# A change to a kernel

A Trainium2 kernel in raw Bass for eight cores. Each change is traced through the code before it is run; then its result is given, and at the end why.

## The inputs

From the reference program:

~~~python
kernel_name = 'mk_prb_d1_jaxref_1024_64761f'
def setup_inputs(seed: int = 0):
    np.random.seed(seed)
    _w = jnp.asarray
    def _L0_attn_setup():
        import jax, jax.numpy as jnp
        import numpy as np
        key = jax.random.key(seed)
        ks = jax.random.split(key, 5)
        B, T, D = (4, 4096, 1024)
        x = jax.random.normal(ks[0], (B, T, D), dtype=jnp.float32)
        Wqkv = jax.random.normal(ks[1], (D, 3 * D), dtype=jnp.float32) * D ** (-0.5)
        bqkv = jax.random.normal(ks[2], (3 * D,), dtype=jnp.float32) * 0.02
        Wout = jax.random.normal(ks[3], (D, D), dtype=jnp.float32) * D ** (-0.5)
        bout = jax.random.normal(ks[4], (D,), dtype=jnp.float32) * 0.02
        return {'x': x, 'Wqkv': Wqkv, 'bqkv': bqkv, 'Wout': Wout, 'bout': bout}
    _L0_attn_in = _L0_attn_setup()
    def _L0_ffn_setup():
        import jax, jax.numpy as jnp
        import numpy as np
        D_IN, D_HID = (1024, 4096)
        def _ternary(key, shape):
            return jax.random.randint(key, shape, -1, 2).astype(jnp.float32)
        def _tlin(x, w, s):
            return jnp.einsum('bsi,oi->bso', x, w) * s
        key = jax.random.key(seed)
        ks = jax.random.split(key, 12)
        inv = lambda fan: 1.0 / np.sqrt(fan).astype(np.float32)
        return {'x': jax.random.normal(ks[0], (4, 2048, D_IN), dtype=jnp.float32), 'w1_w': _ternary(ks[1], (D_HID, D_IN)), 'w1_s': jax.random.uniform(ks[2], (D_HID,), dtype=jnp.float32) * inv(D_IN), 'w2_w': _ternary(ks[3], (D_HID, D_IN)), 'w2_s': jax.random.uniform(ks[4], (D_HID,), dtype=jnp.float32) * inv(D_IN), 'h1_w': _ternary(ks[5], (D_HID, D_HID)), 'h1_s': jax.random.uniform(ks[6], (D_HID,), dtype=jnp.float32) * inv(D_HID), 'h2_w': _ternary(ks[7], (D_HID, D_HID)), 'h2_s': jax.random.uniform(ks[8], (D_HID,), dtype=jnp.float32) * inv(D_HID), 'w3_w': _ternary(ks[9], (D_IN, D_HID)), 'w3_s': jax.random.uniform(ks[10], (D_IN,), dtype=jnp.float32) * inv(D_HID)}
    _L0_ffn_in = _L0_ffn_setup()
    _d = {
        "L0_attn_x": _L0_attn_in["x"],
        "L0_attn_Wqkv": _L0_attn_in["Wqkv"],
        "L0_attn_bqkv": _L0_attn_in["bqkv"],
        "L0_attn_Wout": _L0_attn_in["Wout"],
        "L0_attn_bout": _L0_attn_in["bout"],
        "L0_ffn_w1_w": _L0_ffn_in["w1_w"],
        "L0_ffn_w1_s": _L0_ffn_in["w1_s"],
        "L0_ffn_w2_w": _L0_ffn_in["w2_w"],
        "L0_ffn_w2_s": _L0_ffn_in["w2_s"],
        "L0_ffn_h1_w": _L0_ffn_in["h1_w"],
        "L0_ffn_h1_s": _L0_ffn_in["h1_s"],
        "L0_ffn_h2_w": _L0_ffn_in["h2_w"],
        "L0_ffn_h2_s": _L0_ffn_in["h2_s"],
        "L0_ffn_w3_w": _L0_ffn_in["w3_w"],
        "L0_ffn_w3_s": _L0_ffn_in["w3_s"],
    }
    _x0 = _d["L0_attn_x"]
    _d["L0_attn_x"] = jax.random.normal(jax.random.fold_in(jax.random.key(seed), 1), (4, 4096, 1024), dtype=_x0.dtype)
    del _x0
    return _d
~~~

## The kernel

This version passes the check below. Parts that the changes do not touch are left out, as marked.

~~~python
import numpy as np
import ml_dtypes
import concourse.bass as bass
import concourse.mybir as mybir
from concourse.bass_utils import run_bass_kernel_spmd
from contextlib import ExitStack
F32 = mybir.dt.float32
BF16 = mybir.dt.bfloat16
F16 = mybir.dt.float16
AF = mybir.ActivationFunctionType
ALU = mybir.AluOpType
B, T, D, H = 4, 4096, 1024, 4096
NCORES = 8
TT = 1024
DC = D // 128
# ... lines 16 to 22 left out
MSCALE = 0.0625
# ... lines 24 to 28 left out
NG = 36
OPERAND = [
# ... lines 31 to 39 left out
class Ring:
    def __init__(self):
        self.items = []
        self.at = {}
    def add(self, key):
        self.at[key] = len(self.items)
# ... lines 46 to 65 left out
    place, before, last = {}, {}, {}
    def use(key, *banks):
        place[key] = banks
        before[key] = []
# ... lines 70 to 101 left out
def build_program():
# ... lines 103 to 116 left out
    out_h = nc.dram_tensor("out_fm", [D, T // 2], F32, kind="ExternalOutput").ap()
    part_h = nc.dram_tensor("part_fm", [D, T // 2], F32).ap()
    xn1_h = nc.dram_tensor("xn1", [128, DC * TT], F16).ap()
    RING = ring_order()
    PLACE, BEFORE = psum_order()
    with ExitStack() as ctx:
        en = ctx.enter_context
        cst = en(nc.sbuf_tensor("cst", [128, 168], F32))
# ... lines 125 to 129 left out
        tb = en(nc.sbuf_tensor("tb", [128, 512], F32))
        tu = en(nc.sbuf_tensor("tu", [128, 512], F32))
        ps = en(nc.psum_tensor("ps", [128, 4096], F32))
        BK, BV, BO, S1C, S2C, H1C, H2C, S3C = 8, 16, 24, 32, 64, 96, 128, 160
        def block(b, lo=0, n=8192):
            return blk[:, b * 8192 + lo:b * 8192 + lo + n]
        def chunk(b, c, n=1):
            return block(b, c * 512, n * 512)
        def f32_at(b, lo, n):
            return block(b, lo // 2, 2 * n).bitcast(F32)
        def at(lo, n):
            return blk[:, lo:lo + n]
        ones_b, ones_f, eye = ones_sb[:, 0:128].bitcast(BF16), ones_sb[:, 128:256], ones_sb[:, 256:384]
        xt = [at(g * ROWLEN, ROWLEN) for g in range(NCH)]
        xt_ones = at(0, NCH * ROWLEN).rearrange("p (g e) -> p g e", g=NCH)[:, :, D:ROWLEN]
        wk = [at(33024 + kc * 1024, 1024) for kc in range(DC)]
        xs = [at(lo, 2048).bitcast(F32) for lo in (33024, 35072, 37120, 39168, 51456, 53504, 65552, 67600)]
        xT = [at(lo, 1024) for lo in (45856, 46880, 47904, 48928, 69648, 70672)]
        kt = [at(57344 + u * 2052, 2052) for u in range(4)]
        mixed = [block(10, i * 1024, 1024) for i in range(DC)]
        mixed_bias, mix_buf = at(51456, 1024), [at(52480, 1024), at(53504, 1024)]
        unread = at(49952, 1026).bitcast(BF16)[:, 0:1025]
        kp = [at(51456 + j * 1024, 1024).bitcast(BF16) for j in range(3)]
        kp_odd = tu[:, :].bitcast(BF16)
        rq_b = at(54528, 2048).bitcast(F32)
        small = at(56576, 512).bitcast(F32)
        mv, rstd, nmr, nsq, root = (small[:, lo:lo + n] for lo, n in ((0, 64), (64, 32), (96, 32), (128, 32), (160, 32)))
        bn = [small[:, 192 + 12 * j:204 + 12 * j] for j in range(2)]
        rsum, bias_sq = small[:, 216:217], small[:, 217:218]
        rsum_h = at(57088, 2)[:, 0:1]
        mrow = {}
        lo = 41216
        for i in range(DC):
            mrow[i] = at(lo, row_width(i))
            lo += row_width(i) + 1
        pbuf = [[at(45856 + (2 * j + n) * 1024, 1024) for n in range(2)] for j in range(2)]
# ... lines 166 to 169 left out
        temps = {"a": (ta[:, :], tb[:, :], tu[:, :]),
                 "b": tuple(at(51456 + j * 1024, 1024).bitcast(F32) for j in range(3))}
        x_sums = [block(4), block(10)]
        pt = [f32_at(1, j * 2048, 512) for j in range(8)]
        ot = [f32_at(3, j * 2048, 512) for j in range(8)]
        def sil(t, q):
            lo = 6144 + (11, 12, 21, 22).index(q) * 512
            return x_sums[t][:, lo:lo + 512]
# ... lines 178 to 180 left out
            return x_sums[t][:, (n - 2) * 2048:(n - 1) * 2048].rearrange("p (c t) -> p c t", c=4)
        def rows(buf, c, n=TT):
            return buf[:, c * n:(c + 1) * n]
        def slot(pos, n=2048):
            return ring[:, (pos % NR) * 2048:(pos % NR) * 2048 + n]
        def area(key):
            banks = PLACE[key]
            return ps[:, banks[0] * 512:(banks[-1] + 1) * 512]
        def halves(key):
            return [ps[:, b * 512:(b + 1) * 512] for b in PLACE[key]]
        def bank(k, G):
            n = {1: 0, 2: 0, 6: 1, 7: 1, 4: 1}.get(k, 2 + G % 2)
            return ps[:, n * 512:(n + 1) * 512]
        def sem(name):
            return en(nc.semaphore(name))
        s_ini, s_one = sem("s_ini"), sem("s_one")
        s_x = [sem(f"s_x{j}") for j in range(NXS)]
        s_kt = [sem(f"s_kt{u}") for u in range(4)]
        s_wk = sem("s_wk")
        s_tp, s_G, s_ev, s_U, s_kq, s_bb = sem("s_tp"), sem("s_G"), sem("s_ev"), sem("s_U"), sem("s_kq"), sem("s_bb")
        s_form = sem("s_form")
        s_Bk, s_Bv, s_B, s_kb = sem("s_Bk"), sem("s_Bv"), sem("s_B"), sem("s_kb")
        s_fill = sem("s_fill")
        s_w = [sem(f"s_w{j}") for j in range(NR)]
        s_xo = [sem(f"s_xo{j}") for j in range(4)]
        s_po = [sem(f"s_po{j}") for j in range(4)]
        s_save = sem("s_save")
        s_load = sem("s_load")
        s_pt = [sem(f"s_pt{j}") for j in range(8)]
        s_ot = [sem(f"s_ot{j}") for j in range(8)]
        s_nrm, s_wo, s_row, s_Y, s_Z, s_kv = sem("s_nrm"), sem("s_wo"), sem("s_row"), sem("s_Y"), sem("s_Z"), sem("s_kv")
        s_mm = {kind: sem("s_mm_" + kind) for kind in ("k", "q")}
        s_W = {k: sem(f"s_W{k}") for k in range(1, 8)}
        s_first, s_u2, s_U3 = sem("s_first"), sem("s_u2"), sem("s_U3")
        s_d = {q: sem(f"s_d{q}") for q in (11, 12, 22)}
        s_sil = {q: sem(f"s_sil{q}") for q in (11, 12, 21, 22)}
        s_h = {q: sem(f"s_h{q}") for q in (11, 12, 21, 22)}
        s_ws, s_xT, s_wot = sem("s_ws"), sem("s_xT"), sem("s_wot")
        s_P = {k: sem(f"s_P{k}") for k in range(1, 8)}
        s_take, s_sqq, s_xt, s_mrow = sem("s_take"), sem("s_sqq"), sem("s_xt"), sem("s_mrow")
        s_vln, s_rstd, s_kln, s_root = sem("s_vln"), sem("s_rstd"), sem("s_kln"), sem("s_root")
        s_qln, s_rq = sem("s_qln"), sem("s_rq")
        s_a = sem("s_a")
        s_g = {q: sem(f"s_g{q}") for q in (11, 12, 21, 22)}
        s_bn, s_ag, s_nmr, s_xr, s_kp = (sem(n) for n in ("s_bn", "s_ag", "s_nmr", "s_xr", "s_kp"))
        s_rs, s_rsh, s_py, s_pz, s_p = sem("s_rs"), sem("s_rsh"), sem("s_py"), sem("s_pz"), sem("s_p")
        s_diag, s_kvc = sem("s_diag"), sem("s_kvc")
        s_qs, s_qk, s_add = sem("s_qs"), sem("s_qk"), sem("s_add")
        s_S = {n: sem(f"s_S{n}") for n in range(1, 5)}
        s_T = {n: sem(f"s_T{n}") for n in range(1, 5)}
        s_b, s_u3, s_c22, s_c21, s_c12 = sem("s_b"), sem("s_u3"), sem("s_c22"), sem("s_c21"), sem("s_c12")
        s_y = {q: sem(f"s_y{q}") for q in (11, 12, 21, 22)}
        def own_tile(g):
            return xn_buf[g // 8 % 2].rearrange("p (c t) -> p c t", c=DC)[:, :, g % 8 * 128:(g % 8 + 1) * 128]
        def group_of(t, layer, j):
            return t * NG + LAYER_BASE[layer] + j
        def where(G):
            t, g = divmod(G, NG)
            layer = 0 if g < 16 else 1 if g < 32 else 2
            return t, layer, g - LAYER_BASE[layer]
        def result_count(G):
            t, layer, j = where(G)
            return t * 32 + LAYER_BASE[layer] + j + 1
        def y_count(G):
            t, layer, j = where(G)
            return t * 4 + j + 1
        def t_count(t, layer, q):
            return t * 12 + layer * 4 + q + 1
        def taken(key):
# ... lines 250 to 262 left out
            if kind == "Y" and n == 0:
                return s_p, KV_ORDER.index(0) + 1
            if kind in ("Y", "Z"):
                return s_py if kind == "Y" else s_pz, [j for j in KV_ORDER if j].index(n) + 1
            return s_diag, 1
        def unit_count(t, u):
            return t * 16 + u + 1
# ... lines 270 to 273 left out
        def ring_done(pos):
            kind, i, n = RING.items[pos]
# ... lines 276 to 283 left out
            if kind == "A11":
# ... lines 285 to 288 left out
        for pos, (kind, _, _) in enumerate(RING.items):
# ... lines 290 to 292 left out
        def landed(eng, key):
            pos = RING.at[key]
            eng.wait_ge(s_w[pos % NR], fills[pos])
            return slot(pos)
        def weight_source(kind, i, n):
# ... lines 298 to 303 left out
            quarter = ("A11", "A21", "A22", "A12").index(kind)
            layer, j = where(n)[1:]
            return (h1, h2, w3)[layer][j * 4 + quarter, :, :]
        def pool_program(po):
# ... lines 308 to 310 left out
            def load(key):
                pos = RING.at[key]
                po.dma_start(out=slot(pos), in_=weight_source(*key)).then_inc(s_w[pos % NR], 16)
            for pos, (kind, i, n) in enumerate(RING.items):
# ... lines 315 to 322 left out
                if (kind, i, n) == ("w1", 0, 0):
                    po.wait_ge(s_xt, NCH)
                    for u in range(4):
                        po.dma_start(out=at(33024 + u * 2048, 2048), in_=wqkv[4 + u, :, :]).then_inc(s_wk, 16)
# ... lines 327 to 330 left out
                if pos >= NR:
                    po.wait_ge(*ring_done(pos - NR))
                    if RING.items[pos - NR][0] == "S1":
                        po.wait_ge(s_S[2], ring_done(pos - NR)[1])
                load((kind, i, n))
        def out_rows(j, q):
            return j + (4 if q in (21, 22) else 0)
        Y = [(t, j, q) for t in range(2) for j in range(4) for q in (11, 22, 21, 12)]
        Y_AT = {key: n for n, key in enumerate(Y)}
        def y_place(t, j, q):
            r, col = out_rows(j, q), t * TT + (512 if q in (12, 22) else 0)
            return slice(r * 128, (r + 1) * 128), slice(col, col + 512)
        def sp_program(sp):
            def load_tokens(g):
                sp.dma_start(out=xs[g % NXS], in_=xt_hbm[g * 128:(g + 1) * 128, :]).then_inc(s_x[g % NXS], 16)
            for g in range(NXS):
                if g in (2, 3, 4):
                    sp.wait_ge(s_kt[g - 1], 16)
                load_tokens(g)
                if g == 0:
                    sp.dma_start(out=ones_sb[:, :], in_=ones_h).then_inc(s_one, 16)
            for g in range(NXS, NCH):
                sp.wait_ge(s_xt, g - NXS + 1)
                load_tokens(g)
                if g == 8:
                    sp.dma_start(out=cst[:, :], in_=consts).then_inc(s_ini, 16)
            sp.wait_ge(s_ev, 16)
            sp.dma_start(out=xn1_h, in_=xn_buf[1]).then_inc(s_save, 16)
            sp.wait_ge(s_save, 16)
            sp.wait_ge(s_mm["q"], 2 * DC)
            def load_x(n):
                t, c = divmod(n, DC)
                if n >= 4:
                    sp.wait_ge(s_po[n % 4], 16 * (n // 4))
                sp.dma_start(out=xo[n % 4], in_=x_hbm[c * 128:(c + 1) * 128, t * TT:(t + 1) * TT]
                             ).then_inc(s_xo[n % 4], 16)
            sp.wait_ge(s_kb, 1)
            for n in range(3):
                load_x(n)
            for n in range(2 * DC):
                t, c = divmod(n, DC)
                sp.wait_ge(s_add, n + 1)
                sp.dma_start(out=part_h[c * 128:(c + 1) * 128, t * TT:(t + 1) * TT], in_=xo[n % 4]
# ... lines 374 to 376 left out
            for j in range(4):
                sp.wait_ge(s_po[j], 64)
            def load_part(n):
                t, j, q = Y[n]
                r, col = y_place(t, j, q)
                sp.dma_start(out=pt[n % 8], in_=part_h[r, col]).then_inc(s_pt[n % 8], 16)
            for t in range(2):
                sp.wait_ge(s_P[7], group_of(t, 1, 15) + 1)
                if t == 0:
                    sp.wait_ge(s_P[2], group_of(0, 1, 15) + 1)
                    sp.dma_start(out=xn_buf[0], in_=xn1_h).then_inc(s_load, 16)
                for n in range(16 * t, 16 * t + 8):
                    load_part(n)
                for n in range(16 * t, 16 * t + 16):
# ... lines 391 to 401 stand in the diff
                    pe.wait_ge(*taken(old))
            def gram_step(i, e):
                out, width = area(("G", 0, i)), row_width(i)
                w = kt[e // 2][:, e % 2 * 1026:e % 2 * 1026 + 1025]
                for lo in range(0, width, 512):
                    hi = min(lo + 512, width)
                    m = pe.matmul(out[:, lo:hi], w[:, i * 128:(i + 1) * 128], w[:, i * 128 + lo:i * 128 + hi],
                                  start=(e == 0), stop=(e == DC - 1))
                if e == DC - 1:
                    m.then_inc(s_G, 1)
            def weights_gram():
# ... lines 413 to 422 left out
                for n, i in enumerate(FORMS[4:8]):
# ... lines 424 to 435 left out
            def key_form(g):
# ... lines 437 to 439 left out
                for i in range(DC):
# ... lines 441 to 446 left out
                    for b in range(3):
                        lo, hi = max(i * 128, b * 512), min((b + 1) * 512, D + 1)
                        if lo < hi:
                            m = pe.matmul(out[:, lo:hi], left, mrow[i][:, lo - i * 128:hi - i * 128],
# ... lines 451 to 453 left out
            def query(s, oc):
# ... lines 455 to 458 left out
                for kc in range(DC):
                    w = slot(RING.at[("q", 0, kc // 2)])
                    lo = kc % 2 * 1024 + oc * 128
# ... lines 462 to 498 left out
            def sums_of_column(j):
                for kind in ("Y", "Z") if j else ("Y",):
# ... lines 501 to 512 left out
                    m.then_inc(s_Y if kind == "Y" else s_Z, 1)
            def add_up(m):
                pe.wait_ge(s_p, m + 1)
                part = pbuf[m % 2][0]
# ... lines 517 to 539 left out
            def firsts(t, u):
                for w, kind in (("a", "w1"), ("b", "w2")):
                    landed(pe, (kind, t, u))
                    if u >= 2:
                        pe.wait_ge(s_sil[21] if w == "a" else s_h[21], unit_count(t, u - 2))
                    elif t == 0:
                        room(("chain", 0, u))
                    else:
                        last = group_of(0, 2, 3)
                        if u == 0:
                            pe.wait_ge(s_y[11], y_count(last))
                            pe.wait_ge(s_c21, last + 1)
                        else:
                            pe.wait_ge(s_c12, last + 1)
# ... lines 554 to 579 left out
            def fifths(t, u):
                if t == 0 and u == 0:
                    room(("fifth", 0, 0))
# ... lines 583 to 621 left out
            def attention_out(n, u):
                s, oc = divmod(n, DC)
                pe.wait_ge(s_wot, 64)
                w = wo_sb[oc // 2]
                if n == WO_TILES[u][0]:
                    pe.wait_ge(s_d[11], pair_count("b", 0, u - 1))
                else:
                    pe.wait_ge(s_add, n)
                for kc in range(DC):
                    if oc == 0:
                        pe.wait_ge(s_qk, s * DC + kc + 1)
                    for h in range(2):
                        m = pe.matmul(ps[:, (4 + h) * 512:(5 + h) * 512],
                                      w[:, kc * 256 + oc % 2 * 128:kc * 256 + (oc % 2 + 1) * 128],
# ... lines 636 to 644 stand in the diff
                            pe.wait_ge(s_g[quad], t * 32 + LAYER_BASE[layer - 1] + kc + 1)
                        else:
# ... lines 647 to 662 stand in the diff
                g = G % NG
                if g == 0:
                    pe.wait_ge(s_sil[21], unit_count(t, 14))
                    pe.wait_ge(s_h[21], unit_count(t, 14))
                else:
                    if where(G - 1)[1] < 2:
                        pe.wait_ge(s_g[11], result_count(G - 1))
                    else:
                        pe.wait_ge(s_y[11], y_count(G - 1))
                w = landed(pe, ("A11", t, g))
                product(1, G, w, True)
                if g > 0:
                    finish(G - 1)
# ... lines 676 to 701 stand in the diff
                    transpose_chunk(g + 2)
                key_form(g)
            for s in range(2):
                for oc in range(DC):
                    query(s, oc)
                    if oc in (3, 5, 7):
                        norm_pair(s, oc // 2 - 1)
                    if (s, oc) == (1, 0):
                        norm_pair(0, 3)
            for n, i in enumerate(ROWS):
# ... lines 712 to 714 left out
            for v in range(4):
                landed(pe, ("v", 0, v))
            bias_part()
            for m, j in enumerate(KV_ORDER):
                sums_of_column(j)
                if m > 1:
                    add_up(m - 2)
            add_up(len(KV_ORDER) - 2)
            for t in range(2):
# ... lines 724 to 729 stand in the diff
                ac.wait_ge(s_ag, 2 * m + 2)
                ac.activation(r, mv[:, 4 * m + 1:4 * m + 4:2], AF.Ln, bias=f32(EPS)).then_inc(s_vln, 1)
                ac.wait_ge(s_vln, m + 1)
                ac.activation(r, r, AF.Exp, scale=f32(-0.5)).then_inc(s_rstd, 1)
            def normalise(g):
                ac.wait_ge(s_nmr, g // 2 + 1)
                ac.activation(xt[g][:, 0:D], xs[g % NXS], AF.Identity, bias=nmr[:, g:g + 1],
                              scale=rstd[:, g:g + 1]).then_inc(s_xt, 1)
            def take_form(i):
                ac.wait_ge(s_G, FORMS.index(i) + 1)
                src = area(("G", 0, i))
                ac.activation(mrow[i][:, 0:128], src[:, 0:128], AF.Identity)
                ac.activation(mrow[i][:, 128:row_width(i)], src[:, 128:row_width(i)], AF.Identity,
                              scale=f32(2.0)).then_inc(s_U, 1)
            def take_chunk(g):
                ac.wait_ge(s_tp, g + 1)
                src = area(("T", 0, g)).bitcast(F16).rearrange("p (c t) -> p c t", c=DC)
# ... lines 747 to 752 left out
                ac.activation(dst, src, AF.Identity).then_inc(s_ev, 1)
            def key_roots():
# ... lines 755 to 758 left out
                ac.activation(root, root, AF.Exp, scale=f32(-0.25)).then_inc(s_root, 1)
            def query_norm(s):
# ... lines 761 to 765 left out
                ac.activation(rq_b, rq_b, AF.Exp, scale=f32(-0.5)).then_inc(s_rq, 1)
            def take_q(s, oc):
# ... lines 768 to 771 left out
                ac.activation(dst, area(("q", s, oc)), AF.Identity, bias=cst[:, oc:oc + 1]).then_inc(s_take, 1)
# ... lines 773 to 779 left out
            def take_row(i):
                ac.wait_ge(s_row, ROWS.index(i) + 1)
                ac.activation(mrow[i], area(("row", 0, i))[:, 0:row_width(i)], AF.Identity,
                              scale=MSCALE).then_inc(s_mrow, 1)
# ... lines 784 to 786 left out
            def copy_first(w, t, u):
                ac.wait_ge(s_W[1], pair_count(w, t, u))
                if t + u:
                    ac.wait_ge(s_sil[11] if w == "a" else s_h[11], unit_count(t, u) - 1)
                ac.activation(temps[w][0], chain(w, t, u), AF.Identity).then_inc(s_first, 1)
            def copy_second(w, t, u):
                ac.wait_ge(s_W[6], pair_count(w, t, u))
                if t + u:
                    ac.wait_ge(s_sil[12] if w == "a" else s_h[12], unit_count(t, u) - 1)
                ac.activation(temps[w][1], chain(w, t, u), AF.Identity).then_inc(s_u2, 1)
            def copy_third(w, t, u):
                ac.wait_ge(s_W[7], pair_count(w, t, u))
                if t + u:
                    ac.wait_ge(s_sil[22] if w == "a" else s_h[22], unit_count(t, u) - 1)
                ac.activation(temps[w][2], chain(w, t, u), AF.Identity).then_inc(s_U3, 1)
            def silu(q, t, u):
                src = {11: temps["a"][0], 12: temps["a"][1], 22: temps["a"][2]}.get(q)
                if q == 21:
                    ac.wait_ge(s_W[4], pair_count("a", t, u))
                    src = chain("a", t, u)
                else:
                    ac.wait_ge(s_d[q], pair_count("a", t, u))
                if u:
                    ac.wait_ge(s_h[q], unit_count(t, u) - 1)
                elif t == 0:
                    ac.wait_ge(s_p, len(KV_ORDER))
                col = S1C + 2 * u + (1 if q in (21, 22) else 0)
                ac.activation(sil(t, q), src, AF.Silu, scale=cst[:, col:col + 1]).then_inc(s_sil[q], 1)
            def gate(t):
                if t == 1:
                    ac.wait_ge(s_y[21], 4)
                    ac.wait_ge(s_y[12], 4)
                    ac.wait_ge(s_y[22], 4)
                for u in range(17):
# ... lines 821 to 823 left out
                    else:
                        ac.wait_ge(s_P[1], t * NG + 1)
                        ac.activation(ta[:, :], bank(1, t * NG), AF.Identity).then_inc(s_a, 1)
# ... lines 827 to 836 left out
            def results(G, q, src, after):
                t, layer, j = where(G)
# ... lines 839 to 841 left out
                col = (H1C, H2C)[layer] + n
# ... lines 843 to 846 left out
                ac.activation(chunk(RESULT[layer][q], j), src, AF.Gelu,
                              scale=cst[:, col:col + 1]).then_inc(s_g[q], 1)
# ... lines 849 to 851 left out
            def group(G):
                t, layer, j = where(G)
# ... lines 854 to 856 left out
                if g > 0:
                    ac.wait_ge(s_P[1], G + 1)
                    if where(G - 1)[1] < 2:
                        ac.wait_ge(s_g[21], result_count(G - 1))
                    else:
                        ac.wait_ge(s_y[21], y_count(G - 1))
                    ac.activation(ta[:, :], bank(1, G), AF.Identity).then_inc(s_a, 1)
# ... lines 864 to 896 left out
        def dve_program(ve):
# ... lines 898 to 906 left out
            def shift(m):
                ve.wait_ge(s_rstd, m + 1)
                ve.scalar_tensor_tensor(nmr[:, 2 * m:2 * m + 2], mv[:, 4 * m:4 * m + 4:2], -1.0, rstd[:, 2 * m:2 * m + 2],
                                        ALU.mult, ALU.mult).then_inc(s_nmr, 1)
            def take_form(i):
                ve.wait_ge(s_G, FORMS.index(i) + 1)
                src = area(("G", 0, i))
                ve.tensor_copy(mrow[i][:, 0:128], src[:, 0:128])
                ve.tensor_scalar(mrow[i][:, 128:row_width(i)], src[:, 128:row_width(i)], 2.0, None,
                                 ALU.mult).then_inc(s_form, 1)
            def square_sum(g):
# ... lines 918 to 922 left out
                ve.scalar_tensor_tensor(unread, area(("U", 0, g))[:, 0:D + 1], 1.0, xt[g][:, 0:D + 1],
                                        ALU.mult, ALU.mult, accum_out=nsq[:, g:g + 1]).then_inc(s_kq, 1)
# ... lines 925 to 929 left out
            def scale_chunk(g):
                ve.wait_ge(s_root, 1)
                ve.tensor_scalar(xt[g], xt[g], root[:, g:g + 1], None, ALU.mult).then_inc(s_xr, 1)
            def norm_pair(s, j):
                J = s * 4 + j
                ve.wait_ge(s_sqq, 2 * J + 2)
                ve.tensor_tensor(kp[J % 3], kp[J % 3], kp_odd, ALU.add).then_inc(s_kp, 1)
# ... lines 937 to 939 left out
            def sum_of_roots():
                ve.wait_ge(s_root, 1)
                ve.scalar_tensor_tensor(nsq, root, MSCALE, root, ALU.mult, ALU.mult, accum_out=rsum).then_inc(s_rs, 1)
                ve.wait_ge(s_rs, 1)
                ve.tensor_copy(rsum_h, rsum).then_inc(s_rsh, 1)
            def mix_weights(i):
                bk, bv = bias[:, 0:1024], bias[:, 1024:2048]
                if i == DC:
                    ve.tensor_tensor(mixed_bias, bk, bv, ALU.mult).then_inc(s_B, 1)
# ... lines 949 to 957 left out
                ve.tensor_tensor(mix_buf[i % 2], wk[i], bv, ALU.mult).then_inc(s_Bk, 1)
                ve.tensor_tensor(mixed[i], slot(RING.at[("v", 0, i // 2)])[:, i % 2 * 1024:(i % 2 + 1) * 1024], bk,
                                 ALU.mult).then_inc(s_Bv, 1)
                ve.wait_ge(s_Bk, i + 1)
                ve.wait_ge(s_Bv, i + 1)
                ve.tensor_tensor(mixed[i], mixed[i], mix_buf[i % 2], ALU.add).then_inc(s_B, 1)
            def column_products(m):
# ... lines 965 to 972 left out
                if j == 0:
                    ve.tensor_tensor(a, y, left, ALU.mult).then_inc(s_p, 1)
                    return
                n = [i for i in KV_ORDER if i].index(j)
                ve.tensor_tensor(a, y, left, ALU.mult).then_inc(s_py, 1)
                ve.wait_ge(s_Z, n + 1)
                ve.tensor_tensor(b, z, right, ALU.mult).then_inc(s_pz, 1)
                ve.wait_ge(s_py, n + 1)
                ve.wait_ge(s_pz, n + 1)
                ve.tensor_tensor(a, a, b, ALU.add).then_inc(s_p, 1)
            def extract_kv():
                ve.wait_ge(s_kv, len(KV_ORDER))
                ve.wait_ge(s_qs, 2 * DC)
                ve.scalar_tensor_tensor(rq_b.rearrange("p (c t) -> p c t", c=DC),
                                        area(("kv", 0, 0)).rearrange("p (c t) -> p c t", c=DC), 1.0 / MSCALE,
                                        eye.unsqueeze(1).to_broadcast([128, DC, 128]),
                                        ALU.mult, ALU.mult).then_inc(s_diag, 1)
                ve.wait_ge(s_diag, 1)
                ve.tensor_reduce(kv_acc[:, :], rq_b.rearrange("p (c t) -> p c t", c=DC), mybir.AxisListType.X,
                                 ALU.add).then_inc(s_kvc, 1)
            def scale_by_kv(s, oc):
                ve.wait_ge(s_kvc, 1)
                ve.tensor_scalar(rows(qbuf[s], oc), rows(qbuf[s], oc), kv_acc[:, oc:oc + 1], None,
                                 ALU.mult).then_inc(s_qk, 1)
            def t_sum(n, t, layer, q):
                o = OPERAND[layer]
                count = t_count(t, layer, q)
                if n == 1:
                    out, a, b = o[5], o[5], o[1]
                elif n == 2:
                    ve.wait_ge(s_T[1], count)
                    out, a, b = o[6], o[3], o[5]
                elif n == 3:
                    ve.wait_ge(s_T[2], count)
                    out, a, b = o[7], o[6], o[1]
                else:
                    ve.wait_ge(s_T[2], count)
                    out, a, b = o[4], o[2], o[6]
                ve.tensor_tensor(chunk(out, 4 * q, 4), chunk(a, 4 * q, 4), chunk(b, 4 * q, 4),
                                 ALU.subtract).then_inc(s_T[n], 1)
# ... lines 1013 to 1015 left out
            def weight_sum(t, u, n):
                return slot(RING.at[("sw", t, u)])[:, (n - 1) * 1024:n * 1024].rearrange("p (k c o) -> p k c o", k=2, c=4)
            def unit_sums(t, u):
                landed(ve, ("w1", t, u))
                landed(ve, ("w2", t, u))
                ve.wait_ge(*ring_done(RING.at[("sw", t, u)] - NR))
                w = weight_pair(t, u)
                a11, a21, a22 = w[:, :, 0:4, 0:128], w[:, :, 0:4, 128:256], w[:, :, 4:8, 128:256]
                ve.tensor_tensor(weight_sum(t, u, 1), a21, a22, ALU.add).then_inc(s_ws, 1)
                ve.wait_ge(s_ws, sum_count(t, u, 1))
                ve.tensor_tensor(weight_sum(t, u, 2), weight_sum(t, u, 1), a11, ALU.subtract).then_inc(s_ws, 1)
                ve.tensor_tensor(a21, a11, a21, ALU.subtract).then_inc(s_ws, 1)
            def unit_last_sum(t, u):
# ... lines 1029 to 1032 left out
                ve.tensor_tensor(a12, a12, weight_sum(t, u, 2), ALU.subtract).then_inc(s_ws, 1)
            def input_sum(t, n):
                if n == 1:
                    ve.tensor_tensor(x_part(0, 1), x_part(0, 1), x_part(0, 0), ALU.subtract).then_inc(s_xT, 1)
                elif n == 2:
                    ve.wait_ge(s_xT, 4 * t + 1)
                    ve.tensor_tensor(x_sum(t, 2), x_part(4, 1), x_part(0, 1), ALU.subtract).then_inc(s_xT, 1)
                else:
                    ve.wait_ge(s_xT, 4 * t + 2)
                    a, b = (x_sum(t, 2), x_part(0, 0)) if n == 3 else (x_part(4, 0), x_sum(t, 2))
                    ve.tensor_tensor(x_sum(t, n), a, b, ALU.subtract).then_inc(s_xT, 1)
            def add_temp(w, q, t, u):
# ... lines 1045 to 1050 left out
                ve.tensor_tensor(tmp, ps[:, n * 512:(n + 1) * 512], tmp, ALU.add).then_inc(s_d[q], 1)
            def gate_quarter(q, t, u):
                if q == 21:
                    n = 2 * (u % 2) + 1
                    src = ps[:, n * 512:(n + 1) * 512]
                    ve.wait_ge(s_W[4], pair_count("b", t, u))
                else:
                    src = temps["b"][(11, 12, 22).index(q)]
                    ve.wait_ge(s_d[q], pair_count("b", t, u))
                ve.wait_ge(s_sil[q], unit_count(t, u))
                col = S2C + 2 * u + (1 if q in (21, 22) else 0)
                dst = OPERAND[0][{11: 1, 12: 5, 21: 2, 22: 3}[q]]
                ve.scalar_tensor_tensor(chunk(dst, u), src, cst[:, col:col + 1], sil(t, q),
                                        ALU.mult, ALU.mult).then_inc(s_h[q], 1)
            def h_sums(n, t, quarter):
                ve.wait_ge(s_h[12 if n == 1 else 22], unit_count(t, 4 * quarter + 3))
                t_sum(n, t, 0, quarter)
            def gate(t):
                for u in range(17):
                    tiles = WO_TILES[u] if t == 0 and u < 16 else []
# ... lines 1071 to 1076 stand in the diff
                        add_temp("a", 12, t, u - 1)
                        add_temp("b", 12, t, u - 1)
                        for n in tiles[1:2]:
                            attention_out(n)
                        gate_quarter(22, t, u - 1)
                        gate_quarter(12, t, u - 1)
                    if u < 16:
                        add_temp("a", 11, t, u)
                        add_temp("b", 11, t, u)
                        if t == 0 and u == 0:
                            extract_kv()
                        gate_quarter(11, t, u)
                        unit_last_sum(t, u)
                    if u < 15:
                        unit_sums(t, u + 1)
                    elif u == 15:
                        early_sums(t * NG)
                    if t == 0 and u < 2:
                        if u == 0:
                            input_sum(0, 4)
                        for oc in range(DC):
# ... lines 1098 to 1113 stand in the diff
                c = n % DC
                ve.scalar_tensor_tensor(xo[n % 4], ps[:, 2048:3072], cst[:, BO + c:BO + c + 1],
                                        xo[n % 4], ALU.add, ALU.add).then_inc(s_add, 1)
            def output(G, q, sum_ap, after):
                t, layer, j = where(G)
                if layer < 2:
                    return
                n = Y_AT[(t, j, q)]
                col = S3C + out_rows(j, q)
                ve.wait_ge(*after)
                ve.wait_ge(s_pt[n % 8], 16 * (n // 8 + 1))
                if n >= 8:
                    ve.wait_ge(s_ot[n % 8], 16 * (n // 8))
                ve.scalar_tensor_tensor(ot[n % 8], sum_ap, cst[:, col:col + 1], pt[n % 8],
                                        ALU.mult, ALU.add).then_inc(s_y[q], 1)
            def rest_22(G):
                ve.wait_ge(s_P[7], G + 1)
                if G % NG > 0:
                    prev = G - 1
                    if where(prev)[1] < 2:
                        ve.wait_ge(s_g[22], result_count(prev))
# ... lines 1135 to 1140 stand in the diff
            def rest_21_12(G):
# ... lines 1142 to 1150 stand in the diff
                a21 = landed(ve, ("A21", t, g))
                a22 = landed(ve, ("A22", t, g))
                ve.wait_ge(*ring_done(at["S1"] - NR))
                s1 = slot(at["S1"])
                ve.tensor_tensor(s1, a21, a22, ALU.add).then_inc(s_S[1], 1)
                a11 = landed(ve, ("A11", t, g))
                ve.wait_ge(s_S[1], G + 1)
                ve.tensor_tensor(a21, a11, a21, ALU.subtract).then_inc(s_S[3], 1)
            def group(G):
                t, layer, j = where(G)
                g = G % NG
# ... lines 1162 to 1180 stand in the diff
                    ve.wait_ge(s_g[22], result_count(G - 1) - 2)
                    for q in range(3):
                        t_sum(2, t, layer + 1, q)
                ve.wait_ge(s_P[6], G + 1)
                ve.wait_ge(s_a, G + 1)
                if g > 0:
                    if where(G - 1)[1] < 2:
                        ve.wait_ge(s_g[12], result_count(G - 1))
                    else:
# ... lines 1190 to 1195 stand in the diff
                    for q in range(2):
                        t_sum(4, t, layer, q)
                a12 = landed(ve, ("A12", t, g))
                ve.wait_ge(s_P[2], G + 1)
                ve.wait_ge(s_S[2], G + 1)
                ve.tensor_tensor(a12, a12, a11, ALU.subtract).then_inc(s_S[4], 1)
                output(G, 11, bank(1, G), (s_P[2], G + 1))
                if j == 0:
                    for q in range(2, 4):
                        t_sum(4, t, layer, q)
                if layer < 2 and j % 4 == 0 and j > 0:
# ... lines 1207 to 1220 stand in the diff
            for g in range(2):
                measure(g)
                aggregate(g)
            shift(0)
            take_form(5)
            measure(2)
            measure(3)
            aggregate(2)
            aggregate(3)
            take_form(3)
# ... lines 1231 to 1247 left out
            for j in range(8):
                for g in range(4 * j, 4 * j + 4):
                    scale_chunk(g)
                norm_pair(*divmod(j, 4))
# ... lines 1252 to 1260 left out
            unit_sums(0, 0)
# ... lines 1262 to 1266 left out
            for t in range(2):
                gate(t)
                for g in range(NG):
                    group(t * NG + g)
# ... lines 1271 to 1327 left out
    for core in range(NCORES):
# ... lines 1329 to 1333 left out
    for core in range(NCORES):
# ... lines 1335 to 1338 left out
~~~

## The check

Each version is built for the chip and then run in the instruction-level simulator with its race detector on. The run must end, and the outputs must be finite and agree with the reference within bounds. A version can fail by a data race, a semaphore race, a deadlock, NaN or inf, wrong values, a read of memory that it has not written, or a refusal by the build. The simulator fills memory that was never written with NaN and refuses most reads of bytes that still belong to an earlier tile.

## Change 1, to the kernel above

~~~diff
--- before.py
+++ after.py
@@ -391,11 +391,18 @@
                     _, j, q = Y[n]
                     r, col = y_place(t, j, q)
                     sp.wait_ge(s_y[q], t * 4 + j + 1)
+                    if n == len(Y) - 1:
+                        sp.dma_start(out=out_h[r, col.start:col.start + 256], in_=ot[n % 8][:, 0:256]
+                                     ).then_inc(s_ot[n % 8], 16)
+                        sp.wait_ge(s_y[q], t * 4 + j + 2)
+                        sp.dma_start(out=out_h[r, col.start + 256:col.stop], in_=ot[n % 8][:, 256:512]
+                                     ).then_inc(s_ot[n % 8], 16)
+                        continue
                     sp.dma_start(out=out_h[r, col], in_=ot[n % 8]).then_inc(s_ot[n % 8], 16)
                     if n + 8 < 16 * t + 16:
                         load_part(n + 8)
             for j in range(8):
-                sp.wait_ge(s_ot[j], 64)
+                sp.wait_ge(s_ot[j], 80 if j == (len(Y) - 1) % 8 else 64)
         def pe_program(pe):
             def room(key):
                 for old in BEFORE[key]:
@@ -636,9 +643,9 @@
                                       rows(qbuf[s], kc)[:, h * 512:(h + 1) * 512],
                                       start=(kc == 0), stop=(kc == DC - 1))
                 m.then_inc(s_wo, 1)
-            def product(k, G, w, first):
+            def product(k, G, w, first, part=range(16), half=slice(0, 512)):
                 t, layer, j = where(G)
-                for kc in range(16):
+                for kc in part:
                     if j == 0 and k in (1, 2, 3):
                         quad = {1: 11, 2: 21, 3: 22}[k]
                         if layer > 0:
@@ -647,16 +654,22 @@
                             pe.wait_ge(s_h[quad], unit_count(t, kc))
                     if j == 0 and k >= 4 and kc % 4 == 0:
                         pe.wait_ge(s_T[{4: 4, 5: 1, 6: 2, 7: 3}[k]], t_count(t, layer, kc // 4))
-                    m = pe.matmul(bank(k, G), w[:, kc * 128:(kc + 1) * 128], chunk(OPERAND[layer][k], kc),
+                    m = pe.matmul(bank(k, G)[:, half], w[:, kc * 128:(kc + 1) * 128],
+                                  chunk(OPERAND[layer][k], kc)[:, half],
                                   start=(first and kc == 0), stop=(kc == 15),
                                   skip_group_check=not first)
-                m.then_inc(s_P[k], 1)
+                if kc == 15:
+                    m.then_inc(s_P[k], 1)
             def finish(G):
                 t, _, g = G // NG, 0, G % NG
                 pe.wait_ge(s_u3, G + 1)
                 product(4, G, slot(RING.at[("A22", t, g)]), False)
                 pe.wait_ge(s_c22, G + 1)
                 pe.wait_ge(s_S[4], G + 1)
+                if G == 2 * NG - 1:
+                    for half in (slice(0, 256), slice(256, 512)):
+                        product(3, G, slot(RING.at[("A12", t, g)]), False, half=half)
+                    return
                 product(3, G, slot(RING.at[("A12", t, g)]), False)
             def group(G):
                 t, layer, j = where(G)
@@ -676,26 +689,45 @@
                 else:
                     fourths(t, 15)
                     thirds(t, 15)
-                    pe.wait_ge(s_a, G + 1)
-                    product(2, G, landed(pe, ("A12", t, g)), False)
-                    pe.wait_ge(s_sil[21], unit_count(t, 15))
-                    pe.wait_ge(s_h[21], unit_count(t, 15))
+                if g == NG - 1:
+                    sixth(G, w)
+                    second(G)
+                    seventh(G)
+                    fifth(G)
+                    return
+                if j == 0:
+                    second(G, range(0, 8))
+                    if g == 0:
+                        pe.wait_ge(s_sil[21], unit_count(t, 15))
+                        pe.wait_ge(s_h[21], unit_count(t, 15))
+                    fifth(G)
+                    sixth(G, w)
+                    second(G, range(8, 16))
+                else:
+                    fifth(G)
+                    sixth(G, w)
+                    second(G)
+                seventh(G)
+            def second(G, part=range(16)):
+                t, g = divmod(G, NG)
+                pe.wait_ge(s_a, G + 1)
+                product(2, G, landed(pe, ("A12", t, g)), False, part)
+            def fifth(G):
+                t, g = divmod(G, NG)
                 pe.wait_ge(s_S[1], G + 1)
                 if g > 1:
                     pe.wait_ge(s_c12, G - 1)
                 product(5, G, slot(RING.at[("S1", t, g)]), True)
+            def sixth(G, w):
                 pe.wait_ge(s_S[2], G + 1)
-                if g > 0:
+                if G % NG > 0:
                     pe.wait_ge(s_c21, G)
                 product(6, G, w, True)
-                if g > 0:
-                    pe.wait_ge(s_a, G + 1)
-                    product(2, G, landed(pe, ("A12", t, g)), False)
+            def seventh(G):
+                t, g = divmod(G, NG)
                 pe.wait_ge(s_b, G + 1)
                 pe.wait_ge(s_S[3], G + 1)
-                product(7, G, slot(RING.at[("A21", t, g)]), False)
-                if g == NG - 1:
-                    finish(G)
+                product(7, G, landed(pe, ("A21", t, g)), False)
             weights_gram()
             for g in range(NCH):
                 if g + 2 < NCH:
@@ -724,6 +756,7 @@
                 hidden1(t)
                 for g in range(NG):
                     group(t * NG + g)
+                finish(t * NG + NG - 1)
         def act_program(ac):
             def inverse_deviation(m):
                 r = rstd[:, 2 * m:2 * m + 2]
@@ -1071,6 +1104,13 @@
                     if u > 0:
                         add_temp("a", 22, t, u - 1)
                         add_temp("b", 22, t, u - 1)
+                        if t == 0 and u >= 14:
+                            h_sums(2, t, u - 14)
+                        if t == 1 and u in (5, 9, 13):
+                            if u == 5:
+                                for m in range(8):
+                                    ve.wait_ge(s_ot[m], 32)
+                            h_sums(2, t, u // 4 - 1)
                         for n in tiles[0:1]:
                             attention_out(n)
                         gate_quarter(21, t, u - 1)
@@ -1098,16 +1138,15 @@
                             scale_by_kv(u, oc)
                     if u in (4, 8, 12):
                         h_sums(1, t, u // 4 - 1)
-                        if t == 1:
-                            if u == 4:
-                                for m in range(8):
-                                    ve.wait_ge(s_ot[m], 32)
-                            h_sums(2, t, u // 4 - 1)
-                    if t == 0 and u in (14, 15):
-                        for quarter in ((0, 1), (2,))[u - 14]:
-                            h_sums(2, t, quarter)
                 h_sums(1, t, 3)
+                second_sum(t * NG)
                 h_sums(2, t, 3)
+            def second_sum(G):
+                t, g = divmod(G, NG)
+                s1, a11 = slot(RING.at[("S1", t, g)]), slot(RING.at[("A11", t, g)])
+                ve.wait_ge(s_P[1], G + 1)
+                ve.wait_ge(s_S[3], G + 1)
+                ve.tensor_tensor(a11, s1, a11, ALU.subtract).then_inc(s_S[2], 1)
             def attention_out(n):
                 ve.wait_ge(s_wo, n + 1)
                 ve.wait_ge(s_xo[n % 4], 16 * (n // 4 + 1))
@@ -1135,6 +1174,9 @@
                     else:
                         ve.wait_ge(s_y[22], y_count(prev))
                 ve.tensor_tensor(tu[:, :], bank(7, G), ta[:, :], ALU.add).then_inc(s_u3, 1)
+                if G == NG - 1:
+                    unit_sums(1, 0)
+                ve.wait_ge(s_P[5], G + 1)
                 ve.wait_ge(s_u3, G + 1)
                 ve.tensor_tensor(tu[:, :], bank(5, G), tu[:, :], ALU.add).then_inc(s_c22, 1)
                 output(G, 22, tu[:, :], (s_c22, G + 1))
@@ -1142,9 +1184,25 @@
                 ve.wait_ge(s_P[4], G + 1)
                 ve.tensor_tensor(ta[:, :], bank(4, G), ta[:, :], ALU.add).then_inc(s_c21, 1)
                 output(G, 21, ta[:, :], (s_c21, G + 1))
+                if G == 2 * NG - 1:
+                    last_output(G)
+                    return
                 ve.wait_ge(s_P[3], G + 1)
                 ve.tensor_tensor(tb[:, :], bank(3, G), tb[:, :], ALU.add).then_inc(s_c12, 1)
                 output(G, 12, tb[:, :], (s_c12, G + 1))
+            def last_output(G):
+                t, _, j = where(G)
+                n = Y_AT[(t, j, 12)]
+                scale = cst[:, S3C + out_rows(j, 12):S3C + out_rows(j, 12) + 1]
+                ve.wait_ge(s_b, G + 1)
+                ve.wait_ge(s_pt[n % 8], 16 * (n // 8 + 1))
+                ve.scalar_tensor_tensor(tb[:, :], tb[:, :], scale, pt[n % 8], ALU.mult, ALU.add).then_inc(s_c12, 1)
+                ve.wait_ge(s_c12, G + 1)
+                ve.wait_ge(s_ot[n % 8], 16 * (n // 8))
+                for i, half in enumerate((slice(0, 256), slice(256, 512))):
+                    ve.wait_ge(s_P[3], G + 1 + i)
+                    ve.scalar_tensor_tensor(ot[n % 8][:, half], bank(3, G)[:, half], scale, tb[:, half],
+                                            ALU.mult, ALU.add).then_inc(s_y[12], 1)
             def early_sums(G):
                 t, g = divmod(G, NG)
                 at = {part: RING.at[(part, t, g)] for part in ("S1", "A11", "A21", "A22")}
@@ -1162,19 +1220,16 @@
                 if g > 0:
                     rest_22(G - 1)
                     early_sums(G)
-                s1, a11 = slot(RING.at[("S1", t, g)]), slot(RING.at[("A11", t, g)])
-                ve.wait_ge(s_P[1], G + 1)
-                ve.wait_ge(s_S[3], G + 1)
-                ve.tensor_tensor(a11, s1, a11, ALU.subtract).then_inc(s_S[2], 1)
-                if g > 0:
+                    second_sum(G)
                     rest_21_12(G - 1)
+                a11 = slot(RING.at[("A11", t, g)])
                 if j == 0:
                     if layer > 0:
                         ve.wait_ge(s_g[12], result_count(G - 1))
                         t_sum(1, t, layer, 3)
                         t_sum(2, t, layer, 3)
                         ve.wait_ge(s_P[5], G)
-                    for q in range(4):
+                    for q in range(2):
                         t_sum(3, t, layer, q)
                 if layer < 2 and j == 15:
                     ve.wait_ge(s_P[1], G + 1)
@@ -1190,6 +1245,8 @@
                         ve.wait_ge(s_y[12], y_count(G - 1))
                 ve.tensor_tensor(tb[:, :], bank(6, G), ta[:, :], ALU.add).then_inc(s_b, 1)
                 if j == 0:
+                    for q in range(2, 4):
+                        t_sum(3, t, layer, q)
                     if layer > 0:
                         ve.wait_ge(s_P[6], G)
                         ve.wait_ge(s_g[21], result_count(G - 1))
@@ -1207,14 +1264,12 @@
                     ve.wait_ge(s_g[11], result_count(G - 1))
                     ve.wait_ge(s_g[12], result_count(G - 1))
                     t_sum(1, t, layer + 1, j // 4 - 1)
-                if t == 0 and g == NG - 2:
+                if t == 0 and g in (NG - 3, NG - 2):
                     ve.wait_ge(s_load, 16)
                     ve.wait_ge(s_P[3], group_of(0, 1, 15) + 1)
-                    for n in range(1, 5):
+                    for n in (1, 2) if g == NG - 3 else (3, 4):
                         input_sum(1, n)
                 if g == NG - 1:
-                    if t == 0:
-                        unit_sums(1, 0)
                     rest_22(G)
                     rest_21_12(G)
             bias = slot(RING.at[("bias", 0, 0)])
~~~

### Trace

1. Hunks in order.
 - SP: item n=31 of `Y` is stored as two column halves; the final wait on `s_ot[7]` becomes 80.
 - PE `product`: gains `part` and `half`; `s_P[k]` is raised only at kc=15.
 - PE `finish`: for G=71, product 3 runs once per half.
 - PE `group`: products are reordered, with `second` split at j==0 and 6,2,7,5 at g=35. `finish` of g=35 moves after the loop.
 - DVE `gate`: `h_sums(2,...)` moves; `second_sum` of g=0 moves into `gate`.
 - DVE `rest_22`: gains `unit_sums(1, 0)` and a wait on `s_P[5]`.
 - DVE `last_output`: new, touching `tb`, `pt[7]`, `ot[7]`, `s_c12`, `s_y[12]`.
 - DVE `group`: `t_sum(3)` is split two and two; `input_sum(1,n)` is spread over g=33 and g=34.

2. SP halves. `Y` lists quarters 11, 22, 21, 12, so n=31 is (1,3,12). The first store waits `s_y[12]` >= 1*4+3+1 = 8, the second >= 9. Groups before G=71 raise `s_y[12]` seven times, and `last_output` raises it twice, to 8 and 9. On `s_ot[7]`, items 7, 15, 23 give 48 and the two halves give 32, making 80. That total needs both stores complete, so sharing the semaphore is harmless. The DVE write waits `16 * (n // 8)` = 48, so item 23 has left `ot[7]`. Counts agree.

3. `product` counts. With `part=range(0, 8)` the last kc is 7, so `if kc == 15` withholds the increment; range(8,16) gives exactly one. `start` stays false for product 2, which accumulates on product 1 in bank 0. Products 5 and 6 run between in banks 2+G%2 and 1, so they cannot clear bank 0's bits. For G=71 `s_P[3]` reaches 72 after the first half and 73 after the second.

4. Order at g=0 (G=0). `second(G, range(0, 8))` needs `s_a` >= 1 and `s_h[21]` up to 8. Product 5 takes bank 2, last holding the u=15 chain; `s_sil[21]` and `s_h[21]` at unit 15 are waited just before. Can DVE stall at the moved `second_sum`? It waits `s_P[1]` >= 1 and `s_S[3]` >= 1. Product 1 needs `s_h[11]` of unit 15, raised at u=15, and `s_S[3]` comes from `early_sums` at u==15. Both precede, so no cycle appears. `group` at g=0 skips a second call, and `a11` is defined for the later subtraction.

5. Order at g=16 (j==0). `second` first half, 5, 6, `second` second half, 7. DVE writes `t_sum(3)` for q 0 and 1, waits `s_P[6]` >= 17, writes `tb`, then q 2 and 3. Product 6 needs `s_T[2]`, not `s_T[3]`, so it can finish; product 7 waits `s_T[3]` for each quarter. Closed.

6. Order at g=35. Product 6 waits `s_c21` >= G, raised by `rest_21_12(G - 1)`. Product 7 waits `s_b`. Product 5 now follows 7 and waits `s_c12` >= G-1. DVE would otherwise add bank 5 too early; the new `ve.wait_ge(s_P[5], G + 1)` covers that. In `rest_22(35)`, `unit_sums(1, 0)` sits after `s_u3` and before `s_c22`. PE can still run 5 and 4, but product 3 waits for `s_c22`. The old place was ahead of `s_u3`, so fewer products were available then and more now. Ring order is left out, but the set of available releases only grew.

7. `h_sums(2, 0, quarter)` now runs at u=14, 15, 16. Could quarter 0 at u=14 overwrite a block still read by an attention tile? It was at the end of u=14. `WO_TILES` and the `OPERAND` blocks are left out, so this stays open and carries no verdict. For t=1, u=5, 9, 13 give quarters 0, 1, 2; `h_sums(1)` at u=4, 8, 12 has supplied `s_T[1]`, and the eight `s_ot` waits for 32 go along.

8. `input_sum(1, n)`: n=1,2 at g=33 and n=3,4 at g=34. `s_xT` goes 5, 6, then 7, 8; n=3 waits 4+2 = 6. Both trips wait `s_load` and `s_P[3]` of group 31. Closed.

9. `last_output` arithmetic. `tb` becomes tb*scale+pt, then each half is bank3*scale+tb, equal to the old (bank3+tb)*scale+pt. `s_c12` reaches 72 before the halves read `tb`. Every byte of `ot[7]` is written before its half is stored.

10. `last_output` against PE in PSUM. G=71 gives `bank(3, 71)` = 2+1 = bank 3, one 512-column fp32 bank on 128 partitions. PE runs
 `for half in (slice(0, 256), slice(256, 512)):`
 `product(3, G, slot(RING.at[("A12", t, g)]), False, half=half)`
 with no wait between halves; the operand waits in `product` apply only at j==0, and here j=3. DVE on i=0 does `ve.wait_ge(s_P[3], G + 1 + i)`, that is 72, and reads `bank(3, G)[:, half]`, columns 0 to 255. At count 72 PE proceeds to 16 matmuls writing columns 256 to 511 of the same bank and partitions.

11. Does anything keep those apart? The columns are disjoint, so no byte is shared. The Trainium skill's PSUM page states that a TensorE write and a VectorE read in the same bank and quadrant at once raise a collision even at disjoint columns, and that the hardware does not stall. The only wait that would follow the second half is `s_P[3]` >= 73, and it stands before i=1 only. `s_c22` and `s_S[4]` are met before the first half.

12. Can timing hide it? After product 4, DVE performs the c21 add, output 21 and the scaling of `tb`, while PE runs the first 16 half-width matmuls and then the second 16. At roughly 107 ns per 256-column warm matmul, each half lasts about 1.7 us. Three VectorE passes over 512 fp32 columns take on the order of 2 us. The i=0 read therefore tends to fall inside the second half, and on any schedule nothing orders the two.

13. Forecast: counts, ring releases and reordered products hold as far as printed. The moved `h_sums` at u=14 is unresolved. The clear fault is in bank 3 at G=71, where DVE reads the finished left half while TensorE writes the right half. A PSUM bank conflict is expected, at the very end of the run. What remains uncertain is whether the detector judges by bank or by bytes.

Verdict before the run: it fails with a data race (chance of passing: 35 in 100).

### Result

The version failed with a data race.

~~~text
PsumBankConflict: PSUM bank conflict (core 0): DVE READ(ps) and the earlier PE WRITE(ps) both use PSUM bank 3, partitions 0-31, and nothing orders them: the earlier instruction is PE instruction #12018 and engine DVE is only synchronized with PE instructions through #12002.
Prior Instruction I-14927 :  PE Matmult out=[dt.float32@ps_set+1792:[[4096, 128], [1, 256]]] in=[dt.float16@blk_set+57088:[[90112, 128], [1, 256]], dt.float16@ring_set+12160:[[18432, 128], [1, 128]]] start_tensor_calc=False stop_tensor_calc=True tile_size=(128, 128) tile_position=(0, 0)  update:S[s_P3]++1
Current Instruction I-19257 : DVE TensorScalarPtr out=[dt.float32@blk_set+15872:[[45056, 128], [1, 256]]] in=[dt.float32@ps_set+1536:[[4096, 128], [1, 256]], dt.float32@cst_set+163:[[168, 128], [1, 1]], dt.float32@tb_set:[[512, 128], [1, 256]]] op0=AluOpType.mult reverse0=False op1=AluOpType.add reverse1=False apply_transpose=False is_tensor_scalar_addr=False is_scalar_tensor_tensor=True is_tensor_tensor_scan=False negate_second_output=False  update:S[s_y12]++1
~~~

## Why change 1 failed

Another version passed the same check. Against the failing version (the hunks that bear on the fault; 3 others are left out):

~~~diff
--- before.py
+++ after.py
@@ -191,6 +191,7 @@
         def bank(k, G):
             n = {1: 0, 2: 0, 6: 1, 7: 1, 4: 1}.get(k, 2 + G % 2)
             return ps[:, n * 512:(n + 1) * 512]
+        last_banks = [ps[:, b * 512:b * 512 + 256] for b in (4, 5)]
         def sem(name):
             return en(nc.semaphore(name))
         s_ini, s_one = sem("s_ini"), sem("s_one")
@@ -667,8 +668,12 @@
                 pe.wait_ge(s_c22, G + 1)
                 pe.wait_ge(s_S[4], G + 1)
                 if G == 2 * NG - 1:
-                    for half in (slice(0, 256), slice(256, 512)):
-                        product(3, G, slot(RING.at[("A12", t, g)]), False, half=half)
+                    w = slot(RING.at[("A12", t, g)])
+                    for out, lo in zip(last_banks, (0, 256)):
+                        for kc in range(16):
+                            m = pe.matmul(out, w[:, kc * 128:(kc + 1) * 128],
+                                          chunk(OPERAND[2][3], kc)[:, lo:lo + 256], start=(kc == 0), stop=(kc == 15))
+                        m.then_inc(s_P[3], 1)
                     return
                 product(3, G, slot(RING.at[("A12", t, g)]), False)
             def group(G):
@@ -1190,18 +1195,25 @@
                 ve.wait_ge(s_P[3], G + 1)
                 ve.tensor_tensor(tb[:, :], bank(3, G), tb[:, :], ALU.add).then_inc(s_c12, 1)
                 output(G, 12, tb[:, :], (s_c12, G + 1))
+            def fold_12(G):
+                t, _, j = where(G)
+                n = Y_AT[(t, j, 12)]
+                scale = cst[:, S3C + out_rows(j, 12):S3C + out_rows(j, 12) + 1]
+                ve.wait_ge(s_P[5], G + 1)
+                ve.wait_ge(s_b, G + 1)
+                ve.tensor_tensor(tb[:, :], bank(5, G), tb[:, :], ALU.add).then_inc(s_c12, 1)
+                ve.wait_ge(s_c12, G + 1)
+                ve.wait_ge(s_pt[n % 8], 16 * (n // 8 + 1))
+                ve.scalar_tensor_tensor(tb[:, :], tb[:, :], scale, pt[n % 8], ALU.mult, ALU.add).then_inc(s_fold, 1)
             def last_output(G):
                 t, _, j = where(G)
                 n = Y_AT[(t, j, 12)]
                 scale = cst[:, S3C + out_rows(j, 12):S3C + out_rows(j, 12) + 1]
-                ve.wait_ge(s_b, G + 1)
-                ve.wait_ge(s_pt[n % 8], 16 * (n // 8 + 1))
-                ve.scalar_tensor_tensor(tb[:, :], tb[:, :], scale, pt[n % 8], ALU.mult, ALU.add).then_inc(s_c12, 1)
-                ve.wait_ge(s_c12, G + 1)
+                ve.wait_ge(s_fold, 1)
                 ve.wait_ge(s_ot[n % 8], 16 * (n // 8))
-                for i, half in enumerate((slice(0, 256), slice(256, 512))):
+                for i, (src, half) in enumerate(zip(last_banks, (slice(0, 256), slice(256, 512)))):
                     ve.wait_ge(s_P[3], G + 1 + i)
-                    ve.scalar_tensor_tensor(ot[n % 8][:, half], bank(3, G)[:, half], scale, tb[:, half],
+                    ve.scalar_tensor_tensor(ot[n % 8][:, half], src, scale, tb[:, half],
                                             ALU.mult, ALU.add).then_inc(s_y[12], 1)
             def early_sums(G):
                 t, g = divmod(G, NG)
@@ -1271,6 +1283,8 @@
                         input_sum(1, n)
                 if g == NG - 1:
                     rest_22(G)
+                    if t == 1:
+                        fold_12(G)
                     rest_21_12(G)
             bias = slot(RING.at[("bias", 0, 0)])
             for g in range(2):
~~~

The fault is in the last group, G=71, where `bank(3, 71)` is 2+1 = bank 3. In `finish`, PE runs `for half in (slice(0, 256), slice(256, 512)):`, and each half is 16 matmuls into that one bank, with no wait between them. The first half raises `s_P[3]` to 72. In `last_output`, DVE passes `ve.wait_ge(s_P[3], G + 1 + i)` at i=0 (72) and reads the left 256 columns.

The message shows this pair. DVE reads `ps_set+1536`; PE #12018 writes `ps_set+1792`. #12018 writes the right half and carries `update:S[s_P3]++1`, so it is the last matmul of the second half. DVE is ordered only through #12002, exactly 16 instructions earlier, which fits the last matmul of the first half.

The rule comes from the message and from the Trainium skill's page on PSUM: engines must be kept apart by bank and 32-partition quadrant, not by address. That page measured collisions at disjoint columns, with mostly wrong data for the reader, so on a chip this read could return wrong values wherever the two overlap in time (not run). Before the change, one increment after all 512 columns protected this read.

The repair's `last_banks` puts the halves in banks 4 and 5, each with its own `start=(kc == 0)`. `fold_12` first adds product 5 from bank 3 into `tb`. The DVE read in bank 4 now shares no bank with the PE write in bank 5, which is a cure.

The trace in hindsight. The forecast was right, for the right cause. Steps 10 and 11 decided it: bank 3, count 72 releasing DVE while 16 more matmuls follow, and only `s_P[3]` >= 73 closing the second half. Recounted: `s_P[3]` 72 then 73, `s_y[12]` 8 then 9, `s_ot[7]` 48+32 = 80, 12018-12002 = 16. 

The closing doubt, bank or bytes, is settled: the message objects with disjoint columns. Step 7's doubt over `h_sums` rested on the left-out `WO_TILES` and `OPERAND` blocks, and step 6's ring claim on left-out ring lines. None of the printed repair hunks touches those lines, but 3 hunks are left out, so the pass suggests, without proving, that neither was a fault. No second fault was named.

To carry over. When one PSUM product is split into column halves so that VectorE can start early, check whether both halves lie in the same bank. A per-half semaphore orders the bytes of its half, not TensorE's next write into that bank and quadrant.
